# A change to a kernel

A Trainium2 kernel in raw Bass. Each change is traced through the code before it is run; then its result is given, and at the end why.

## The inputs

From the reference program:

~~~python
kernel_name = 'mk_vit_tower_d1_tok_img768_r4_f00210'
~~~

The reference program's inputs, by name, type and shape:

~~~text
x: float32 [16, 3, 64, 64]
L0_tok_W0: float32 [64, 48]
L0_tok_b0: float32 [64]
L0_tok_W1: float32 [64, 192]
L0_tok_b1: float32 [64]
L0_tok_W2: float32 [64, 768]
L0_tok_b2: float32 [64]
L0_tok_Wf: float32 [192, 192]
L0_tok_bf: float32 [192]
L0_tok_idx0: int32 [4096]
L0_tok_idx1: int32 [1024]
L0_tok_idx2: int32 [256]
L0_attn_W_attn: float32 [192, 576]
L0_attn_b_attn: float32 [576]
L0_attn_W_proj: float32 [192, 192]
L0_attn_b_proj: float32 [192]
L0_ffn_weights_in: float32 [21, 192]
L0_ffn_weights_out: float32 [21, 192]
~~~

## The kernel

This version passes the check below. Parts that the changes do not touch are left out, as marked.

~~~python
import concourse.bass as bass
from concourse import mybir
from contextlib import ExitStack
B, CH, IMG = 16, 3, 64
GP, EMB = 16, 64
D = 3 * EMB
S = IMG * IMG // GP
P = 128
TT = S // P
NT = B * TT
H, HS = 12, 16
HALF = D // 2
F0, F1, F2 = CH, 4 * CH, 16 * CH
T1, T2 = S // 4, S // 16
NODES = 21
NCO = 32
# ... lines 17 to 23 stand in the diff
    def __init__(self, pair, off):
        self.pair, self.off = pair, off
        number = off if isinstance(pair, int) else None
        self.first, self.second, self.last = number == 0, number == 1, number == B - 1
    def __add__(self, n):
        return Image(self.pair, self.off + n)
    def __sub__(self, n):
        return Image(self.pair, self.off - n)
# ... lines 32 to 38 stand in the diff
    ACT = mybir.ActivationFunctionType
    AX = mybir.AxisListType
    ctx = ExitStack()
    with ctx:
        def sb(name, shape, dt=fp32):
            return ctx.enter_context(nc.sbuf_tensor(name, shape, dt))
# ... lines 45 to 54 stand in the diff
        WFS = sb("WFS", [EMB, 3, D])
        WA = sb("WA", [HALF, 2, 3 * D])
        WP = sb("WP", [HALF, 2, D])
        WIN = sb("WIN", [HALF, 2, NODES])
# ... lines 59 to 69 left out
        HT = sb("HT", [P, NT, D])
# ... lines 71 to 74 left out
        RSTD = sb("RSTD", [P, NT])
        NMR = sb("NMR", [P, NT])
        XN = sb("XN", [P, TT, D])
# ... lines 78 to 87 stand in the diff
        ONT = sb("ONT", [HALF, 2, S])
        H2 = sb("H2", [P, TT, D])
        MV2 = sb("MV2", [P, TT, 2])
        ST2 = sb("ST2", [P, TT, 6])
        CO = sb("CO", [P, NT, NCO])
        with ExitStack() as early:
# ... lines 94 to 99 left out
            G1T = tok("G1T", [HALF, 2, B, T1])
            G2T = tok("G2T", [F2, GP, B, T2])
            E1 = tok("E1", [EMB, B * T1])
            E2 = tok("E2", [EMB, B * T2])
# ... lines 104 to 111 stand in the diff
        LG = sb("LG", [P, NT, NODES])
        GE = sb("GE", [P, NT, NODES])
        SG = sb("SG", [P, NT, NODES])
# ... lines 115 to 119 left out
        BANK = [ctx.enter_context(nc.psum_tensor(f"bank{i}", [P, 512], fp32)) for i in range(8)]
        ld_idx, ld_const, ld_interp, ld_z2 = sem("ld_idx"), sem("ld_const"), sem("ld_interp"), sem("ld_z2")
        g2_in, g1_in = sem("g2_in"), sem("g1_in")
        g1r_ok, g0r_ok = sem("g1r_ok"), sem("g0r_ok")
        g0_in = [sem(f"g0_in{t}") for t in range(TT)]
        pe_a, pe_d = sem("pe_a"), sem("pe_d")
        act_a, dve_d = sem("act_a"), sem("dve_d")
        va_init = sem("va_init")
        stat, var_ok, sd_ok, rstd_ok, nmr_ok = sem("stat"), sem("var_ok"), sem("sd_ok"), sem("rstd_ok"), sem("nmr_ok")
        xn_ok, xt_ps, xnt_ok, qk_ps, p0_ok, r_ok, p1_ok, p2_ok = [
            sem(n) for n in ("xn_ok", "xt_ps", "xnt_ok", "qk_ps", "p0_ok", "r_ok", "p1_ok", "p2_ok")]
        stored, stacked = sem("stored"), sem("stacked")
# ... lines 132 to 138 stand in the diff
        x2_ok, x2t_ps, x2t_ok, lg_ps, lg_ok, ge_ok, tree = [
            sem(n) for n in ("x2_ok", "x2t_ps", "x2t_ok", "lg_ps", "lg_ok", "ge_ok", "tree")]
# ... lines 141 to 147 stand in the diff
        MA, MB = 6, 7
        block = ctx.enter_context(nc.Block())
        @block.sync
        def _(sp):
            for t, src in ((I2, ix2), (I1, ix1), (I0, ix0)):
                sp.dma_start(t[:, :], src).then_inc(ld_idx, 16)
            sp.dma_start(ID[:, :], identf).then_inc(ld_const, 16)
            sp.dma_start(W2S[:, :, :], w2t.rearrange("(g f) e -> f g e", g=GP)).then_inc(ld_const, 16)
            sp.dma_start(W1S[:, :, :], w1t.rearrange("(g f) e -> f g e", g=2)).then_inc(ld_const, 16)
            sp.dma_start(WFS[:, :, :], wft.rearrange("(l e) o -> e l o", l=3)).then_inc(ld_const, 16)
            sp.dma_start(W0S[:, :], w0).then_inc(ld_const, 16)
            sp.dma_start(BC[:, :], bcol).then_inc(ld_const, 16)
            for t, src in ((BFB, bf), (BV, bv), (BP, bp)):
                sp.dma_start(t[:, :], src.rearrange("(a n) -> a n", a=1).broadcast_to([P, D])).then_inc(ld_const, 16)
            sp.dma_start(LH[GP * F0:P, :, :].rearrange("k (b t) n -> k b (t n)", b=B),
                         interp.rearrange("k (a n) -> k a n", a=1).broadcast_to([T2 + T1, B, S])).then_inc(ld_interp, 16)
            sp.dma_start(BQK[:, :], bqk).then_inc(ld_const, 16)
            sp.dma_start(WA[:, :, :], wa.rearrange("(k p) n -> p k n", k=2)).then_inc(ld_const, 16)
            sp.dma_start(WP[:, :, :], wp.rearrange("(k p) n -> p k n", k=2)).then_inc(ld_const, 16)
            sp.dma_start(WIN[:, :, :], wint.rearrange("(k p) n -> p k n", k=2)).then_inc(ld_const, 16)
# ... lines 168 to 175 stand in the diff
                sp.dma_start(RH[GP * F0:GP * F0 + T2, b, :], Z2[r:r + T2, b // 8, :]).then_inc(ld_z2, 16)
            def restack(b, par):
                def fixed(value):
                    return value if isinstance(value, int) else sp.snap(value)
                image, part0, part12 = fixed(b.count(1)), fixed(b.count(2, 2)), fixed(b.count(1, 1))
                in_dram = fixed(b.count(16 * PARTS, 16 * PARTS))
                for n, (ready, value) in enumerate(((p0_ok, part0), (p1_ok, part12), (p2_ok, part12))):
                    sp.wait_ge(ready, value)
# ... lines 184 to 194 stand in the diff
                for par in range(2):
                    restack(Image(i, 2 + par), par)
            for k in range(NT // 4):
                sp.wait_ge(o_ok, 2 * k + 2)
                sp.dma_start(out[4 * k * P:(4 * k + 4) * P, :].rearrange("(t p) d -> p t d", p=P),
                             OUTS[:, 2 * (k % 2):2 * (k % 2) + 2, :].rearrange("p a (t d) -> p (a t) d", d=D)).then_inc(out_ok[k % 2], 16)
            for n in range(2):
                sp.wait_ge(out_ok[n], 16 * (NT // 8))
        @block.gpsimd
        def _(pool):
            pool.wait_ge(ld_idx, 48)
            for j in range(2):
                pool.indirect_dma_start(G2[:, j, :], None, x2, bass.IndirectOffsetOnAxis(ap=I2[:, j:j + 1], axis=0)).then_inc(g2_in, 16)
            for j in range(GP // 2):
                pool.indirect_dma_start(G1[:, j, :], None, x1, bass.IndirectOffsetOnAxis(ap=I1[:, j:j + 1], axis=0)).then_inc(g1_in, 16)
            for t in range(TT):
                for g in range(GP):
                    j = t * GP + g
                    pool.indirect_dma_start(G0[:, t, g, :], None, x0, bass.IndirectOffsetOnAxis(ap=I0[:, j:j + 1], axis=0)).then_inc(g0_in[t], 16)
            for i in range(2):
                pool.memset(VA[i][:, :, :, HS:32], 0.0).then_inc(va_init, 1)
# ... lines 216 to 230 stand in the diff
            job = 0
            def a_bank():
                return BANK[job % 4]
            for b in range(B):
                act.wait_ge(pe_a, job + 1)
                nc.scalar.copy(G2T[:, :, b, :], a_bank()[0:F2, 0:2 * P].rearrange("f (g t) -> f g t", t=T2)).then_inc(act_a, 1)
# ... lines 237 to 241 left out
            nc.scalar.copy(Z2[:, :, :], a_bank()[:, 0:2 * D].rearrange("p (a d) -> p a d", a=2)).then_inc(act_a, 1)
# ... lines 243 to 248 left out
            nc.scalar.copy(RH[0:GP * F0, :, :], C0[:, :].rearrange("p (a d) -> p a d", a=1).broadcast_to([GP * F0, B, D])).then_inc(act_a, 1)
# ... lines 250 to 258 left out
            def front(b):
                act.wait_ge(xt_ps, b.count(1, 1))
                nc.scalar.copy(XNT[:, :, :], BANK[MB][0:HALF, :].rearrange("p (k s) -> p k s", k=2)).then_inc(xnt_ok, 1)
            def first_part(b, w):
                act.wait_ge(qk_ps, b.count(2, w + 1))
                if w == 0 and not b.first:
                    act.wait_ge(stored, b.count(16 * PARTS))
                for m in range(2):
                    ins = nc.scalar.activation(PART[0][:, 2 * w + m, :], BANK[MB][0:HALF, m * S:(m + 1) * S],
                                               ACT.Identity, bias=BQK[:, 2 * w + m:2 * w + m + 1])
                ins.then_inc(p0_ok, 1)
            def outputs_t(b):
# ... lines 271 to 301 stand in the diff
            step(Image(0, 0), 0, True, False)
            with act.Fori(0, (B - 2) // 2) as i:
# ... lines 304 to 311 stand in the diff
                act.wait_ge(x2t_ps, k + 1)
                if k >= 4:
                    act.wait_ge(lg_ps, k - 3)
                nc.scalar.copy(X2T[k % 4][:, :, :], BANK[k % 2][0:HALF, 0:2 * P].rearrange("p (k s) -> p k s", k=2)).then_inc(x2t_ok, 1)
            act.wait_ge(lg_ok, NT // 8)
            nc.scalar.activation(GE[:, :, :], LG[:, :, :], ACT.Gelu).then_inc(ge_ok, 1)
            for k in range(NT):
# ... lines 319 to 321 left out
                nc.scalar.copy(COT[k % 4][:, :], BANK[k % 2][0:NCO, 0:P]).then_inc(cot_ok, 1)
        @block.vector
        def _(dve):
            dve.wait_ge(ld_const, 16 * N_CONST)
# ... lines 326 to 330 left out
            for q in range(4):
                dve.wait_ge(pe_d, job + 1)
                nc.vector.tensor_copy(G1T[:, :, 4 * q:4 * q + 4, :],
                                      d_bank()[0:HALF, :].rearrange("p (b g t) -> p g b t", b=4, g=2)).then_inc(dve_d, 1)
                job += 1
            dve.wait_ge(pe_d, job + 1)
            nc.vector.tensor_tensor(CB[:, :], d_bank()[:, 0:D], BFB[:, :], ALU.add).then_inc(dve_d, 1)
# ... lines 338 to 342 left out
            for q in range(B // 2):
                dve.wait_ge(pe_d, job + 1)
                nc.vector.tensor_tensor(RH[T1:P, 2 * q:2 * q + 2, :], d_bank()[T1:P, 0:2 * D].rearrange("p (b d) -> p b d", b=2),
                                        CB[T1:P, :].rearrange("p (a d) -> p a d", a=1).broadcast_to([T1, 2, D]), ALU.add).then_inc(dve_d, 1)
                job += 1
            done = 0
            for t in range(TT):
# ... lines 350 to 352 left out
                for q in range(B // 2):
                    dve.wait_ge(pe_d, job + 1)
                    view = HT[:, :, :].rearrange("p (b t) d -> p b t d", t=TT)[:, 2 * q:2 * q + 2, t, :]
                    nc.vector.tensor_copy(view, d_bank()[:, 0:2 * D].rearrange("p (b d) -> p b d", b=2)).then_inc(dve_d, 1)
                    job += 1
                    dve.wait_ge(dve_d, job)
                    for b in (2 * q, 2 * q + 1):
                        nc.vector.bn_stats(ST[:, TT * b + t, :], HT[:, TT * b + t, :]).then_inc(stat, 1)
# ... lines 361 to 364 left out
            def rstd(round_):
                nc.vector.tensor_scalar(VE[:, :], MV[:, :, 1], EPS, None, ALU.add).then_inc(var_ok, 1)
                dve.wait_ge(sd_ok, round_)
                nc.vector.reciprocal(RSTD[:, :], SD[:, :]).then_inc(rstd_ok, 1)
                dve.wait_ge(rstd_ok, round_)
# ... lines 370 to 376 stand in the diff
                for t in range(TT):
                    k = b.count(TT, t)
                    ins = nc.vector.tensor_scalar(XN[:, t, :], HT[:, bass.ds(k, 1), :].rearrange("p a d -> p (a d)"),
                                                  RSTD[:, bass.ds(k, 1)], NMR[:, bass.ds(k, 1)], ALU.mult, ALU.add)
# ... lines 381 to 393 stand in the diff
                    dve.wait_ge(p2_ok, b.count(1))
                for m in range(2):
                    ins = nc.vector.scalar_tensor_tensor(RES[:, 2 * w + m, :], BANK[MB][0:HALF, m * S:(m + 1) * S],
                                                         BQK[:, 2 * w + m:2 * w + m + 1], PART[0][:, 2 * w + m, :], ALU.add, ALU.subtract)
                ins.then_inc(r_ok, 1)
            def middle(b):
                dve.wait_ge(r_ok, b.count(2, 2))
                nc.vector.tensor_copy(PART[1][:, :, :], RES[:, :, :]).then_inc(p1_ok, 1)
            def values(b, par):
                dve.wait_ge(v_ps, b.count(1, 1))
                if not (b.first or b.second):
                    dve.wait_ge(av_ps, (b - 1).count(3))
                for t in range(TT):
                    ins = nc.vector.tensor_tensor(VA[par][:, t, :, 0:HS], BANK[MB][:, t * D:(t + 1) * D].rearrange("p (h d) -> p h d", h=H),
                                                  BV[:, :].rearrange("p (h d) -> p h d", h=H), ALU.add)
                ins.then_inc(v_ok, 1)
            def normalise(b, t):
                dve.wait_ge(t1_ps, b.count(2, t + 1))
                o = BANK[MA][:, 0:3 * P].rearrange("p (h c) -> p h c", h=H)
                nc.vector.reciprocal(RC[:, t, :], o[:, :, HS]).then_inc(rc_ok, 1)
# ... lines 414 to 426 stand in the diff
                nc.vector.tensor_tensor(H2[:, :, :], BANK[MA][:, 0:2 * D].rearrange("p (t d) -> p t d", t=2), hv, ALU.add).then_inc(h2_ok, 1)
                dve.wait_ge(h2_ok, b.count(2, 1))
                nc.vector.tensor_tensor(H2[:, :, :], H2[:, :, :], BP[:, :].rearrange("p (a d) -> p a d", a=1).broadcast_to([P, 2, D]),
                                        ALU.add).then_inc(h2_ok, 1)
                dve.wait_ge(h2_ok, b.count(2, 2))
# ... lines 432 to 438 left out
                nc.vector.tensor_scalar(MV[:, bass.ds(b.count(TT), TT), :], MV2[:, :, :], 1.0, None, ALU.mult).then_inc(mvh_ok, 1)
            def step(b, par, has_front, has_back):
                if has_front:
                    norm(b + 1)
# ... lines 443 to 466 stand in the diff
            norm(Image(0, 0))
            rest(Image(0, 0), 0)
            rest(Image(0, 0), 1)
# ... lines 470 to 482 left out
            for k in range(NT):
                if k >= 4:
                    dve.wait_ge(x2t_ps, k - 3)
                nc.vector.tensor_scalar(X2[:, k % 4, :], HT[:, k, :], RSTD[:, k:k + 1], NMR[:, k:k + 1], ALU.mult, ALU.add).then_inc(x2_ok, 1)
                if k % 8 == 7 and k > 8:
                    g = k // 8 - 1
                    dve.wait_ge(lg_ps, 8 * (g + 1))
                    nc.vector.tensor_copy(LG[:, 8 * g:8 * g + 8, :], BANK[4 + g % 2][:, 0:8 * NODES].rearrange("p (t n) -> p t n", t=8)).then_inc(lg_ok, 1)
            g = NT // 8 - 1
            dve.wait_ge(lg_ps, NT)
            nc.vector.tensor_copy(LG[:, 8 * g:8 * g + 8, :], BANK[4 + g % 2][:, 0:8 * NODES].rearrange("p (t n) -> p t n", t=8)).then_inc(lg_ok, 1)
# ... lines 494 to 503 left out
            for lo, hi in ((0, 1), (1, 3), (3, 7), (7, 10)):
                kids = RE[:, :, 2 * lo + 1:2 * hi + 1].rearrange("p t (n c) -> p t n c", c=2)
                nc.vector.tensor_tensor(kids[:, :, :, 0], RE[:, :, lo:hi], NS[:, :, lo:hi], ALU.mult).then_inc(tree, 1)
# ... lines 507 to 511 left out
            nc.vector.tensor_tensor(CO[:, :, 21:32], RE[:, :, 10:21], GE[:, :, 10:21], ALU.mult).then_inc(tree, 1)
# ... lines 513 to 515 left out
            nc.vector.tensor_tensor(kids[:, :, :, 0], QQ[:, :, :], NS[:, :, 0:10], ALU.mult).then_inc(co_ok, 1)
            nc.vector.tensor_tensor(kids[:, :, :, 1], QQ[:, :, :], SG[:, :, 0:10], ALU.mult).then_inc(co_ok, 1)
# ... lines 518 to 524 left out
        def _(pe):
# ... lines 526 to 536 left out
            for b in range(B):
                bank = a_bank()
# ... lines 539 to 542 left out
            bank = a_bank()
# ... lines 544 to 549 left out
            for q in range(4):
                bank = d_bank()
# ... lines 552 to 556 left out
            bank = a_bank()
# ... lines 558 to 562 left out
            nc.tensor.matmul(d_bank()[:, 0:D], BC[:, 0:1].broadcast_to([EMB, P]), WFS[:, 0, :], start=True, stop=True).then_inc(pe_d, 1)
# ... lines 564 to 567 left out
            for c in range(2):
                bank = a_bank()
# ... lines 570 to 575 left out
            for q in range(B // 2):
                bank = d_bank()
# ... lines 578 to 582 left out
            for t in range(TT):
                pe.wait_ge(g0r_ok, t + 1)
                for q in range(4):
                    bank = a_bank()
# ... lines 587 to 595 left out
                for q in range(B // 2):
                    bank = d_bank()
# ... lines 598 to 602 left out
                    jd += 1
            pe.wait_ge(act_a, 29)
            pe.wait_ge(dve_d, 30)
# ... lines 606 to 612 stand in the diff
                ins.then_inc(xt_ps, 1)
            def qk(b, w):
                pe.wait_ge(xnt_ok, b.count(1, 1))
                if w == 1:
                    pe.wait_ge(r_ok, b.count(2, 1))
                for m in range(2):
                    for k in range(2):
                        ins = nc.tensor.matmul(BANK[MB][0:HALF, m * S:(m + 1) * S], WA[:, k, (2 * w + m) * HALF:(2 * w + m + 1) * HALF],
# ... lines 621 to 627 stand in the diff
                                               start=k == 0, stop=k == 1)
                ins.then_inc(v_ps, 1)
            def scores(b, par, u):
                n = SU * par + u
                if b.first:
                    if u >= 2:
                        pe.wait_ge(max_ok, u - 1)
# ... lines 635 to 684 stand in the diff
                    pe.wait_ge(ot_ok, b.count(2))
                if g == 0:
                    pe.wait_ge(v_ok, b.count(1, 1))
                bank = BANK[O_BANK[g // 2]]
                c = (g % 2) * S
                for j in range(4):
                    nc.tensor.matmul(bank[32 * j:32 * j + 32, c:c + S], VA[par][:, 0, 4 * g + j, :],
                                     PT[:, 3 * g + j // 2, (j % 2) * S:(j % 2 + 1) * S], start=True, stop=False, skip_group_check=True)
                for j in range(4):
                    ins = nc.tensor.matmul(bank[32 * j:32 * j + 32, c + P:c + S], VA[par][:, 1, 4 * g + j, :],
                                           PT[:, 3 * g + 2, j * P:(j + 1) * P], start=False, stop=True, skip_group_check=True)
                ins.then_inc(av_ps, 1)
            def out_t(b, t):
                pe.wait_ge(ot_ok, b.count(2, 2))
                if t == 1:
# ... lines 700 to 705 stand in the diff
            def on_t(b):
                pe.wait_ge(on_ok, b.count(2, 2))
                for k in range(2):
                    for t in range(TT):
                        ins = nc.tensor.transpose(BANK[MA][0:HALF, k * S + t * P:k * S + (t + 1) * P], ON[:, t, k * HALF:(k + 1) * HALF], ID[:, :])
                ins.then_inc(t2_ps, 1)
            def project(b):
                pe.wait_ge(ont_ok, b.count(1, 1))
                for t in range(TT):
                    for k in range(2):
# ... lines 716 to 757 stand in the diff
            v_proj(Image(0, 0))
            pe.wait_ge(v_ok, 1)
            step(Image(0, 0), 0, True, False)
            with pe.Fori(0, (B - 2) // 2) as i:
                step(Image(i, 1), 1, True, True)
# ... lines 763 to 768 stand in the diff
            on_t(last)
            project(last)
# ... lines 771 to 788 left out
            def output(k):
# ... lines 790 to 792 left out
                ins = nc.tensor.matmul(BANK[4 + (k // 2) % 2][:, (k % 2) * D:(k % 2 + 1) * D], COT[k % 4][:, :], WEX[:, :], start=True, stop=True)
                if k % 2:
# ... lines 795 to 801 stand in the diff
                nc.tensor.transpose(BANK[k % 2][0:NCO, 0:P], CO[:, k, :], ID[:, :]).then_inc(cot_ps, 1)
                if k >= 1:
# ... lines 804 to 815 left out
def kernel(x, L0_tok_W0, L0_tok_b0, L0_tok_W1, L0_tok_b1, L0_tok_W2, L0_tok_b2, L0_tok_Wf, L0_tok_bf,
# ... lines 817 to 821 left out
    x = np.asarray(x)
    def patches(p):
# ... lines 824 to 838 stand in the diff
        "ix1": i1.reshape(T1, 2, GP // 2).transpose(1, 0, 2).reshape(P, GP // 2),
        "ix2": i2.reshape(T2, 2, GP // 2).transpose(2, 0, 1).reshape(P, 2),
# ... lines 841 to 855 stand in the diff
    nc = bacc.Bacc("TRN2", target_bir_lowering=False, num_devices=1)
    args = [nc.dram_tensor(n, a.shape, mybir.dt.from_np(a.dtype), kind="ExternalInput").ap() for n, a in arrays.items()]
    out = nc.dram_tensor("out", (B * S, D), mybir.dt.float32, kind="ExternalOutput").ap()
    parts = nc.dram_tensor("parts", (B, PARTS, 4, HALF, S), mybir.dt.bfloat16, kind="Internal").ap()
# ... lines 860 to 862 left out
~~~

## The check

Each version is built for the chip and then run in the instruction-level simulator with its race detector on. The run must end, and the outputs must be finite and agree with the reference within bounds. A version can fail by a data race, a semaphore race, a deadlock, NaN or inf, wrong values, a read of memory that it has not written, or a refusal by the build. The simulator fills memory that was never written with NaN and refuses most reads of bytes that still belong to an earlier tile.

## Change 1, to the kernel above

~~~diff
--- before.py
+++ after.py
@@ -17,7 +17,9 @@
 EPS = 1e-5
 PARTS = 3
 KQ = 6 * HS
-NM = 2 * H
+KM = KQ + 2
+G = 3
+HG = H // G
 SU = 9
 SCALE = 0.25
 class Image:
@@ -32,7 +34,7 @@
     def count(self, per, more=0):
         return self.pair * (2 * per) + (self.off * per + more)
 def vit_tower_kernel(nc, x0, x1, x2, ix0, ix1, ix2, w0, w1t, w2t, wft, bcol, bf,
-                     wa, bqk, bv, wp, bp, wint, wext, identf, identb, maskq, maskk, sel, interp,
+                     wa, bqk, bv, wp, bp, wint, wext, identf, identb, maskq, interp,
                      out, parts):
     fp32, bf16, i32 = mybir.dt.float32, mybir.dt.bfloat16, mybir.dt.int32
     ALU = mybir.AluOpType
@@ -45,10 +47,9 @@
         def sem(name):
             return ctx.enter_context(nc.semaphore(name))
         ID = sb("ID", [P, P])
+        CARRY = sb("CARRY", [1, 2])
         IDB = sb("IDB", [P, P], bf16)
         MASKQ = sb("MASKQ", [P, 4, P], bf16)
-        MASKK = sb("MASKK", [P, 4, P], bf16)
-        SEL = sb("SEL", [NM, H, P], bf16)
         W0S = sb("W0S", [EMB, GP * F0])
         W1S = sb("W1S", [HALF, 2, EMB])
         W2S = sb("W2S", [F2, GP, EMB])
@@ -78,10 +79,12 @@
         XNT = sb("XNT", [HALF, 2, S])
         PART = [sb(f"PART{i}", [HALF, 4, S], bf16) for i in range(PARTS)]
         RES = sb("RES", [HALF, 4, S])
+        QS = [sb(f"QS{i}", [KM, H, S], bf16) for i in range(2)]
+        KS = [sb(f"KS{i}", [KM, H, S], bf16) for i in range(2)]
         VA = [sb(f"VA{i}", [P, TT, H, 32]) for i in range(2)]
         MX = sb("MX", [P, TT, H])
-        MP = sb("MP", [P, TT, 2, H], bf16)
-        MT = sb("MT", [NM, S], bf16)
+        MP = sb("MP", [P, G, TT, 2, HG], bf16)
+        MT = sb("MT", [2 * HG, G, S], bf16)
         OT = sb("OT", [P, 3, S])
         RC = sb("RC", [P, TT, H])
         ON = sb("ON", [P, TT, D])
@@ -104,8 +107,6 @@
             Z2 = tok("Z2", [P, 2, D])
             LH = tok("LH", [P, NT, P])
             RH = tok("RH", [P, B, D])
-        QS = [sb(f"QS{i}", [KQ, H, S], bf16) for i in range(2)]
-        KS = [sb(f"KS{i}", [KQ, H, S], bf16) for i in range(2)]
         PT = sb("PT", [P, SU, 512])
         X2 = sb("X2", [P, 4, D])
         X2T = [sb(f"X2T{i}", [HALF, 2, P]) for i in range(4)]
@@ -132,7 +133,7 @@
         v_ps, v_ok = sem("v_ps"), sem("v_ok")
         s_ps, max_ok, mh_ok, mp_ok, mt_ps, mt_ok = [
             sem(n) for n in ("s_ps", "max_ok", "mh_ok", "mp_ok", "mt_ps", "mt_ok")]
-        st_ps, exp_ok, av_ps, ot_ok = sem("st_ps"), sem("exp_ok"), sem("av_ps"), sem("ot_ok")
+        st_ps, exp_ok, av_ps, ot_ok, m_in, cut_ok, carried = [sem(n) for n in ("st_ps", "exp_ok", "av_ps", "ot_ok", "m_in", "cut_ok", "carried")]
         t1_ps, rc_ok, on_ok, t2_ps, ont_ok, pj_ps, h2_ok = [
             sem(n) for n in ("t1_ps", "rc_ok", "on_ok", "t2_ps", "ont_ok", "pj_ps", "h2_ok")]
         st2_ok, mv2_ok, mvh_ok = sem("st2_ok"), sem("mv2_ok"), sem("mvh_ok")
@@ -141,7 +142,7 @@
         co_ok, cot_ps, cot_ok, o_ps, o_ok = [
             sem(n) for n in ("co_ok", "cot_ps", "cot_ok", "o_ps", "o_ok")]
         out_ok = [sem(f"out_ok{n}") for n in range(2)]
-        N_CONST = 18
+        N_CONST = 16
         S_BANK = [0, 1]
         T_BANK = [2, 3]
         O_BANK = [4, 5]
@@ -168,8 +169,6 @@
             sp.dma_start(WEX[:, :], wext).then_inc(ld_const, 16)
             sp.dma_start(IDB[:, :], identb).then_inc(ld_const, 16)
             sp.dma_start(MASKQ[:, :, :], maskq.rearrange("q (a k) -> q a k", a=1).broadcast_to([P, 4, P])).then_inc(ld_const, 16)
-            sp.dma_start(MASKK[:, :, :], maskk.rearrange("q (a k) -> q a k", a=1).broadcast_to([P, 4, P])).then_inc(ld_const, 16)
-            sp.dma_start(SEL[:, :, :], sel).then_inc(ld_const, 16)
             sp.wait_ge(act_a, 18)
             for b in range(B):
                 r = (b % 8) * T2
@@ -184,11 +183,14 @@
                     sp.dma_start(parts[bass.ds(image, 1), n, :, :, :].rearrange("a m p s -> p (a m) s"),
                                  PART[n][:, :, :]).then_inc(stored, 16)
                 sp.wait_ge(stored, in_dram)
-                view = parts[bass.ds(image, 1), :, :, :, :].rearrange("a n (w m) p s -> (a n) w (m p) s", w=2)
-                for r, (pq, pk) in enumerate(((0, 0), (0, 1), (0, 2), (1, 0), (1, 1), (2, 0))):
-                    for dst, w, n in ((QS[par], 0, pq), (KS[par], 1, pk)):
-                        sp.dma_start(dst[r * HS:(r + 1) * HS, :, :],
-                                     view[n, w, :, :].rearrange("(h d) s -> d h s", h=H)).then_inc(stacked, 16)
+                view = parts[bass.ds(image, 1), :, :, :, :].rearrange("a n (w m) p s -> (a n) w (m p s)", w=2)
+                for w, dst in ((0, QS[par]), (1, KS[par])):
+                    row = 0
+                    for n in (3, 2, 1):
+                        src = view[0:n, w, :] if w else view[3 - n:4 - n, w, :].broadcast_to([n, H * HS * S])
+                        sp.dma_start(dst[row:row + n * HS, :, :].rearrange("r h s -> r (h s)"),
+                                     src.rearrange("n (d c) -> n d c", d=HS)).then_inc(stacked, 16)
+                        row += n * HS
             for par in range(2):
                 restack(Image(0, par), par)
             with sp.Fori(0, (B - 2) // 2) as i:
@@ -216,15 +218,41 @@
             pool.wait_ge(va_init, 2)
             for i in range(2):
                 pool.memset(VA[i][:, :, :, HS:HS + 1], 1.0).then_inc(va_init, 1)
+                pool.wait_ge(va_init, 3 + 2 * i)
+                pool.memset(KS[i][KQ:KM, :, :], 1.0).then_inc(va_init, 1)
+                pool.wait_ge(va_init, 4 + 2 * i)
+            pool.memset(CARRY[:, :], 0.0).then_inc(va_init, 1)
             pool.memset(CO[:, :, 0:1], 0.0).then_inc(va_init, 1)
+            pool.wait_ge(va_init, 8)
             def low(b):
                 pool.wait_ge(p1_ok, b.count(1, 1))
                 pool.tensor_tensor(PART[2][:, :, :], RES[:, :, :], PART[1][:, :, :], ALU.subtract).then_inc(p2_ok, 1)
+            def causal(b, g):
+                for r in range(3):
+                    if r != 1:
+                        n = 2 * g + (r == 2)
+                        if not (b.first and n == 0):
+                            pool.wait_ge(carried, b.count(6, n))
+                        pool.wait_ge(exp_ok, b.count(SU, 3 * g + (2 if r == 0 else 3)))
+                        pool.tensor_tensor(CARRY[:, 1:2], CARRY[:, 0:1], CARRY[:, 0:1], ALU.add).then_inc(carried, 1)
+                    n = 2 if r < 2 else 4
+                    e = PT[:, 3 * g + r, :].rearrange("p (h q) -> p h q", h=n)[:, :, 0:P]
+                    pool.affine_select(out=e, in_=e, compare_op=ALU.is_ge, fill=0.0, base=0,
+                                       pattern=[[0, n], [1, P]], channel_multiplier=-1).then_inc(cut_ok, 1)
+            def step(b, has_front, has_back):
+                if has_back:
+                    causal(b - 1, 2)
+                if has_front:
+                    low(b + 1)
+                causal(b, 0)
+                causal(b, 1)
             low(Image(0, 0))
-            with pool.Fori(0, B // 2 - 1) as i:
-                for par in range(2):
-                    low(Image(i, 1 + par))
-            low(Image(0, B - 1))
+            step(Image(0, 0), True, False)
+            with pool.Fori(0, (B - 2) // 2) as i:
+                step(Image(i, 1), True, True)
+                step(Image(i, 2), True, True)
+            step(Image(0, B - 1), False, True)
+            causal(Image(0, B - 1), 2)
         @block.scalar
         def _(act):
             act.wait_ge(ld_const, 16 * N_CONST)
@@ -271,31 +299,48 @@
                 act.wait_ge(t2_ps, b.count(1, 1))
                 nc.scalar.copy(ONT[:, :, :], BANK[MA][0:HALF, :].rearrange("p (k s) -> p k s", k=2)).then_inc(ont_ok, 1)
             def out_group(b, late):
+                if not b.first and not late:
+                    act.wait_ge(t1_ps, b.count(2))
                 if late:
                     act.wait_ge(av_ps, b.count(3, 3))
                     nc.scalar.copy(OT[:, 2, :], BANK[O_BANK[1]][:, 0:S]).then_inc(ot_ok, 1)
                 else:
                     act.wait_ge(av_ps, b.count(3, 2))
                     nc.scalar.copy(OT[:, 0:2, :], BANK[O_BANK[0]][:, :].rearrange("p (g s) -> p g s", g=2)).then_inc(ot_ok, 1)
+            def exps(b, par, g):
+                for v in range(3 * g, 3 * g + 3):
+                    act.wait_ge(st_ps, b.count(SU, v + 1))
+                    if not b.first and v % 3 == 0:
+                        act.wait_ge(av_ps, (b - 1).count(3, g + 1))
+                    nc.scalar.activation(PT[:, v, :], BANK[T_BANK[(SU * par + v) % 2]][:, :], ACT.Exp, scale=SCALE).then_inc(exp_ok, 1)
+            def maxima(b, par, g):
+                act.wait_ge(mt_ps, b.count(G, g + 1))
+                bank = MA if g == 0 else MB
+                nc.scalar.copy(MT[:, g, :], BANK[bank][0:2 * HG, 0:S // 2].bitcast(bf16)).then_inc(mt_ok, 1)
+                act.wait_ge(mt_ok, b.count(G, g + 1))
+                for part in range(2):
+                    act.dma_start(QS[par][KQ + part:KQ + part + 1, HG * g:HG * (g + 1), :],
+                                  MT[HG * part:HG * (part + 1), g, :]).then_inc(m_in, 16)
             def step(b, par, has_front, has_back):
+                if has_front:
+                    front(b + 1)
+                if has_back:
+                    out_group(b - 1, False)
+                if has_front:
+                    first_part(b + 1, 0)
+                if has_back:
+                    exps(b - 1, 1 - par, 2)
+                maxima(b, par, 0)
+                if has_front:
+                    first_part(b + 1, 1)
                 if has_back:
                     out_group(b - 1, True)
-                if has_front:
-                    front(b + 1)
-                    first_part(b + 1, 0)
-                    first_part(b + 1, 1)
+                exps(b, par, 0)
+                maxima(b, par, 1)
                 if has_back:
                     outputs_t(b - 1)
-                act.wait_ge(mt_ps, b.count(1, 1))
-                nc.scalar.copy(MT[:, :], BANK[MB][0:NM, 0:S // 2].bitcast(bf16)).then_inc(mt_ok, 1)
-                for v in range(SU):
-                    act.wait_ge(st_ps, b.count(SU, v + 1))
-                    if has_back and v % 3 == 0:
-                        act.wait_ge(av_ps, (b - 1).count(3, v // 3 + 1))
-                    nc.scalar.activation(PT[:, v, :], BANK[T_BANK[(SU * par + v) % 2]][:, :], ACT.Exp, scale=SCALE).then_inc(exp_ok, 1)
-                if has_back:
-                    act.wait_ge(t1_ps, b.count(2))
-                out_group(b, False)
+                exps(b, par, 1)
+                maxima(b, par, 2)
             front(Image(0, 0))
             first_part(Image(0, 0), 0)
             first_part(Image(0, 0), 1)
@@ -304,8 +349,11 @@
                 step(Image(i, 1), 1, True, True)
                 step(Image(i, 2), 0, True, True)
             step(Image(0, B - 1), 1, False, True)
-            out_group(Image(0, B - 1), True)
-            outputs_t(Image(0, B - 1))
+            last = Image(0, B - 1)
+            out_group(last, False)
+            exps(last, 1, 2)
+            out_group(last, True)
+            outputs_t(last)
             act.wait_ge(var_ok, 2)
             nc.scalar.activation(SD[:, :], VE[:, :], ACT.Sqrt).then_inc(sd_ok, 1)
             for k in range(NT):
@@ -370,7 +418,7 @@
                 nc.vector.scalar_tensor_tensor(NMR[:, :], MV[:, :, 0], -1.0, RSTD[:, :], ALU.mult, ALU.mult).then_inc(nmr_ok, 1)
             dve.wait_ge(stat, 2 * NT)
             rstd(1)
-            dve.wait_ge(va_init, 4)
+            dve.wait_ge(va_init, 6)
             def norm(b):
                 if not b.first:
                     dve.wait_ge(xt_ps, b.count(1))
@@ -381,13 +429,14 @@
                 ins.then_inc(xn_ok, 1)
             def row_max(b, par, u):
                 dve.wait_ge(s_ps, b.count(SU, u + 1))
-                if u == 0 and not b.first:
-                    dve.wait_ge(mp_ok, b.count(1))
+                if u % 3 == 0 and not b.first:
+                    dve.wait_ge(mp_ok, (b - 1).count(G, u // 3 + 1))
                 bank = BANK[S_BANK[(SU * par + u) % 2]]
-                if u < 3:
-                    nc.vector.reduce_max(MX[:, 0, 4 * u:4 * u + 4], bank[:, :].rearrange("p (h k) -> p h k", h=4), AX.X).then_inc(max_ok, 1)
+                g, r = u // 3, u % 3
+                if r == 0:
+                    nc.vector.reduce_max(MX[:, 0, HG * g:HG * (g + 1)], bank[:, :].rearrange("p (h k) -> p h k", h=4), AX.X).then_inc(max_ok, 1)
                 else:
-                    nc.vector.reduce_max(MX[:, 1, 2 * (u - 3):2 * (u - 3) + 2], bank[:, :].rearrange("p (h k) -> p h k", h=2), AX.X).then_inc(max_ok, 1)
+                    nc.vector.reduce_max(MX[:, 1, HG * g + 2 * r - 2:HG * g + 2 * r], bank[:, :].rearrange("p (h k) -> p h k", h=2), AX.X).then_inc(max_ok, 1)
             def rest(b, w):
                 dve.wait_ge(p0_ok, b.count(2, w + 1))
                 if w == 0 and not b.first:
@@ -414,13 +463,14 @@
                 dve.wait_ge(rc_ok, b.count(2, t + 1))
                 nc.vector.tensor_tensor(ON[:, t, :].rearrange("p (h c) -> p h c", h=H), o[:, :, 0:HS],
                                         RC[:, t, :].rearrange("p (h a) -> p h a", a=1).broadcast_to([P, H, HS]), ALU.mult).then_inc(on_ok, 1)
-            def minus_max(b):
-                dve.wait_ge(max_ok, b.count(SU, SU))
+            def minus_max(b, g):
+                dve.wait_ge(max_ok, b.count(SU, 3 * g + 3))
                 if not b.first:
-                    dve.wait_ge(mt_ps, b.count(1))
-                nc.vector.tensor_scalar(MP[:, :, 0, :], MX[:, :, :], -1.0, None, ALU.mult).then_inc(mh_ok, 1)
-                dve.wait_ge(mh_ok, b.count(1, 1))
-                nc.vector.scalar_tensor_tensor(MP[:, :, 1, :], MX[:, :, :], -1.0, MP[:, :, 0, :], ALU.mult, ALU.subtract).then_inc(mp_ok, 1)
+                    dve.wait_ge(mt_ps, (b - 1).count(G, g + 1))
+                mx = MX[:, :, HG * g:HG * (g + 1)]
+                nc.vector.tensor_scalar(MP[:, g, :, 0, :], mx, -1.0, None, ALU.mult).then_inc(mh_ok, 1)
+                dve.wait_ge(mh_ok, b.count(G, g + 1))
+                nc.vector.scalar_tensor_tensor(MP[:, g, :, 1, :], mx, -1.0, MP[:, g, :, 0, :], ALU.mult, ALU.subtract).then_inc(mp_ok, 1)
             def residual(b):
                 dve.wait_ge(pj_ps, b.count(1, 1))
                 hv = HT[:, bass.ds(b.count(TT), TT), :]
@@ -443,24 +493,26 @@
                 row_max(b, par, 0)
                 row_max(b, par, 1)
                 row_max(b, par, 2)
-                if has_back:
-                    normalise(b - 1, 0)
+                minus_max(b, 0)
+                if has_front:
+                    rest(b + 1, 0)
                 row_max(b, par, 3)
-                if has_front:
-                    rest(b + 1, 0)
-                row_max(b, par, 4)
-                if has_back:
-                    normalise(b - 1, 1)
-                row_max(b, par, 5)
                 if has_front:
                     rest(b + 1, 1)
                     middle(b + 1)
+                row_max(b, par, 4)
+                if has_back:
+                    normalise(b - 1, 0)
+                row_max(b, par, 5)
+                minus_max(b, 1)
+                if has_back:
+                    normalise(b - 1, 1)
                 row_max(b, par, 6)
                 row_max(b, par, 7)
+                if has_front:
+                    values(b + 1, 1 - par)
                 row_max(b, par, 8)
-                minus_max(b)
-                if has_front:
-                    values(b + 1, 1 - par)
+                minus_max(b, 2)
                 if has_back:
                     residual(b - 1)
             dve.wait_ge(nmr_ok, 1)
@@ -606,7 +658,7 @@
             def xn_t(b):
                 pe.wait_ge(xn_ok, b.count(1, 1))
                 if not (b.first or b.second):
-                    pe.wait_ge(mt_ok, (b - 1).count(1))
+                    pe.wait_ge(mt_ok, (b - 2).count(G, G))
                 for k in range(2):
                     for t in range(TT):
                         ins = nc.tensor.transpose(BANK[MB][0:HALF, k * S + t * P:k * S + (t + 1) * P], XN[:, t, k * HALF:(k + 1) * HALF], ID[:, :])
@@ -621,7 +673,10 @@
                                                XNT[:, k, :], start=k == 0, stop=k == 1)
                 ins.then_inc(qk_ps, 1)
             def v_proj(b):
-                pe.wait_ge(r_ok, b.count(2, 2))
+                if b.first:
+                    pe.wait_ge(r_ok, 2)
+                else:
+                    pe.wait_ge(mt_ok, (b - 1).count(G, 2))
                 for t in range(TT):
                     for k in range(2):
                         ins = nc.tensor.matmul(BANK[MB][:, t * D:(t + 1) * D], XNT[:, k, t * P:(t + 1) * P], WA[:, k, 2 * D:3 * D],
@@ -635,50 +690,54 @@
                 else:
                     pe.wait_ge(max_ok, b.count(SU, u - 1))
                 bank = BANK[S_BANK[n % 2]]
-                if u < 3:
-                    for j in range(4):
-                        h = 4 * u + j
-                        nc.tensor.matmul(bank[:, j * P:(j + 1) * P], QS[par][:, h, 0:P], KS[par][:, h, 0:P], start=j == 0, stop=False)
+                g, r = u // 3, u % 3
+                if r == 0:
+                    for j in range(HG):
+                        h = HG * g + j
+                        nc.tensor.matmul(bank[:, j * P:(j + 1) * P], QS[par][0:KQ, h, 0:P], KS[par][0:KQ, h, 0:P], start=j == 0, stop=False)
                     nc.tensor.matmul(bank[:, :], IDB[:, :], MASKQ[:, :, :].rearrange("p a k -> p (a k)"), start=False, stop=True).then_inc(s_ps, 1)
                 else:
                     for j in range(2):
-                        h = 2 * (u - 3) + j
-                        nc.tensor.matmul(bank[:, j * S:(j + 1) * S], QS[par][:, h, P:S], KS[par][:, h, :], start=j == 0, stop=False)
+                        h = HG * g + 2 * (r - 1) + j
+                        nc.tensor.matmul(bank[:, j * S:(j + 1) * S], QS[par][0:KQ, h, P:S], KS[par][0:KQ, h, :], start=j == 0, stop=False)
                     nc.tensor.matmul(bank[:, :].rearrange("p (h k) -> p h k", h=2)[:, :, P:S], IDB[:, :], MASKQ[:, 0:2, :],
                                      start=False, stop=True).then_inc(s_ps, 1)
-            def max_t(b):
-                pe.wait_ge(mp_ok, b.count(1, 1))
-                if not b.last:
+            def max_t(b, g):
+                pe.wait_ge(mp_ok, b.count(G, g + 1))
+                bank = MA if g == 0 else MB
+                if g == 0 and not (b.first or b.second):
+                    pe.wait_ge(h2_ok, (b - 1).count(2))
+                if g == 1 and not b.last:
+                    pe.wait_ge(r_ok, b.count(2, 4))
+                if g == 2 and not b.last:
                     pe.wait_ge(v_ok, b.count(1, 2))
+                if g > 0 and b.last:
+                    pe.wait_ge(mt_ok, b.count(G, 0 if g == 1 else 2))
                 for t in range(TT):
-                    ins = nc.tensor.transpose(BANK[MB][0:NM, t * P // 2:(t + 1) * P // 2].bitcast(bf16), MP[:, t, :, :].rearrange("p a h -> p (a h)"), IDB[:, :])
+                    ins = nc.tensor.transpose(BANK[bank][0:2 * HG, t * P // 2:(t + 1) * P // 2].bitcast(bf16),
+                                              MP[:, g, t, :, :].rearrange("p a h -> p (a h)"), IDB[:, :])
                 ins.then_inc(mt_ps, 1)
             def scores_t(b, par, v):
-                n = SU * par + v
                 if b.first:
                     if v >= 2:
                         pe.wait_ge(exp_ok, v - 1)
                 else:
                     pe.wait_ge(exp_ok, b.count(SU, v - 1))
-                bank = BANK[T_BANK[n % 2]]
+                bank = BANK[T_BANK[(SU * par + v) % 2]]
                 g, r = v // 3, v % 3
+                if r == 0:
+                    pe.wait_ge(m_in, b.count(G * 32, 32 * (g + 1)))
                 if r < 2:
-                    hs = [4 * g + 2 * r, 4 * g + 2 * r + 1]
-                    for j, h in enumerate(hs):
-                        nc.tensor.matmul(bank[:, j * S:(j + 1) * S], KS[par][:, h, 0:P], QS[par][:, h, :], start=j == 0, stop=False)
-                    for j, h in enumerate(hs):
-                        nc.tensor.matmul(bank[:, j * S:(j + 1) * S], SEL[:, h, :], MT[:, :], start=False, stop=False)
-                    nc.tensor.matmul(bank[:, :].rearrange("p (h k) -> p h k", h=2)[:, :, 0:P], IDB[:, :], MASKK[:, 0:2, :],
-                                     start=False, stop=True).then_inc(st_ps, 1)
+                    for j in range(2):
+                        h = HG * g + 2 * r + j
+                        ins = nc.tensor.matmul(bank[:, j * S:(j + 1) * S], KS[par][:, h, 0:P], QS[par][:, h, :], start=j == 0, stop=j == 1)
                 else:
-                    for j in range(4):
-                        h = 4 * g + j
-                        nc.tensor.matmul(bank[:, j * P:(j + 1) * P], KS[par][:, h, P:S], QS[par][:, h, P:S], start=j == 0, stop=False)
-                    for j in range(4):
-                        nc.tensor.matmul(bank[:, j * P:(j + 1) * P], SEL[:, 4 * g + j, :], MT[:, P:S], start=False, stop=False)
-                    nc.tensor.matmul(bank[:, :], IDB[:, :], MASKK[:, :, :].rearrange("p a k -> p (a k)"), start=False, stop=True).then_inc(st_ps, 1)
+                    for j in range(HG):
+                        h = HG * g + j
+                        ins = nc.tensor.matmul(bank[:, j * P:(j + 1) * P], KS[par][:, h, P:S], QS[par][:, h, P:S], start=j == 0, stop=j == HG - 1)
+                ins.then_inc(st_ps, 1)
             def weighted(b, par, g):
-                pe.wait_ge(exp_ok, b.count(SU, 3 * g + 3))
+                pe.wait_ge(cut_ok, b.count(SU, 3 * g + 3))
                 if g == 0 and not b.first:
                     pe.wait_ge(ot_ok, (b - 1).count(2, 1))
                 if g == 2 and not b.first:
@@ -700,6 +759,8 @@
                     pe.wait_ge(on_ok, b.count(2, 1))
                 elif b.last:
                     pe.wait_ge(h2_ok, b.count(2))
+                else:
+                    pe.wait_ge(mt_ok, b.count(G, G + 1))
                 for g in range(3):
                     ins = nc.tensor.transpose(BANK[MA][:, g * P:(g + 1) * P], OT[:, g, t * P:(t + 1) * P], ID[:, :])
                 ins.then_inc(t1_ps, 1)
@@ -716,42 +777,48 @@
                         ins = nc.tensor.matmul(BANK[MA][:, t * D:(t + 1) * D], ONT[:, k, t * P:(t + 1) * P], WP[:, k, :], start=k == 0, stop=k == 1)
                 ins.then_inc(pj_ps, 1)
             def step(b, par, has_front, has_back):
-                pe.wait_ge(stacked, (b + 1).count(12 * 16))
+                pe.wait_ge(stacked, b.count(6 * 16, 6 * 16))
                 scores(b, par, 0)
+                scores(b, par, 1)
+                if has_front:
+                    xn_t(b + 1)
+                if has_back:
+                    weighted(b - 1, 1 - par, 1)
+                scores(b, par, 2)
+                if has_front:
+                    qk(b + 1, 0)
+                if has_back:
+                    for v in range(6, 9):
+                        scores_t(b - 1, 1 - par, v)
+                max_t(b, 0)
+                if has_front:
+                    qk(b + 1, 1)
                 if has_back:
                     weighted(b - 1, 1 - par, 2)
-                scores(b, par, 1)
-                if has_front:
-                    xn_t(b + 1)
-                scores(b, par, 2)
+                scores(b, par, 3)
+                scores(b, par, 4)
                 if has_back:
                     out_t(b - 1, 0)
-                scores(b, par, 3)
-                if has_front:
-                    qk(b + 1, 0)
-                scores(b, par, 4)
+                scores(b, par, 5)
+                for v in range(2):
+                    scores_t(b, par, v)
                 if has_back:
                     out_t(b - 1, 1)
-                scores(b, par, 5)
-                if has_front:
-                    qk(b + 1, 1)
+                scores_t(b, par, 2)
+                max_t(b, 1)
+                if has_back:
+                    on_t(b - 1)
                 scores(b, par, 6)
-                if has_back:
-                    on_t(b - 1)
                 scores(b, par, 7)
+                if has_front:
+                    v_proj(b + 1)
                 scores(b, par, 8)
-                if has_front:
-                    v_proj(b + 1)
                 if has_back:
                     project(b - 1)
-                max_t(b)
-                pe.wait_ge(mt_ok, b.count(1, 1))
-                for v in range(6):
+                for v in range(3, 6):
                     scores_t(b, par, v)
                 weighted(b, par, 0)
-                for v in range(6, 9):
-                    scores_t(b, par, v)
-                weighted(b, par, 1)
+                max_t(b, 2)
             xn_t(Image(0, 0))
             qk(Image(0, 0), 0)
             qk(Image(0, 0), 1)
@@ -763,6 +830,9 @@
                 step(Image(i, 2), 0, True, True)
             step(Image(0, B - 1), 1, False, True)
             last = Image(0, B - 1)
+            weighted(last, 1, 1)
+            for v in range(6, 9):
+                scores_t(last, 1, v)
             weighted(last, 1, 2)
             out_t(last, 0)
             out_t(last, 1)
@@ -795,7 +865,7 @@
                     ins.then_inc(o_ps, 1)
             pe.wait_ge(co_ok, 2)
             pe.wait_ge(lg_ok, NT // 8)
-            pe.wait_ge(va_init, 5)
+            pe.wait_ge(va_init, 8)
             for k in range(NT):
                 if k >= 2:
                     pe.wait_ge(cot_ok, k - 1)
@@ -824,15 +894,14 @@
         h = IMG // p
         t = x.reshape(B, CH, h, p, h, p).transpose(2, 4, 0, 3, 5, 1)
         return t.reshape(h * h, B * p * p * CH)
+    def by_width(a):
+        return a.reshape(a.shape[:-1] + (2, H, HS)).swapaxes(-1, -2).reshape(a.shape)
+    w_attn, b_attn = np.asarray(L0_attn_W_attn), np.asarray(L0_attn_b_attn)
     i0, i1, i2 = (np.asarray(i) for i in (L0_tok_idx0, L0_tok_idx1, L0_tok_idx2))
     wout = np.asarray(L0_ffn_weights_out)
     bf16 = mybir.dt.np(mybir.dt.bfloat16)
     tri = np.tril(np.ones((P, P), bool))
     masked = np.float32(-2.0 ** 126)
-    select = np.zeros((NM, H, P), np.float32)
-    for part in range(2):
-        for h in range(H):
-            select[part * H + h, h, :] = 1
     arrays = {
         "x0": patches(1), "x1": patches(2), "x2": patches(4),
         "ix0": i0.reshape(TT, P, GP).transpose(1, 0, 2).reshape(P, TT * GP),
@@ -841,15 +910,13 @@
         "w0": np.asarray(L0_tok_W0), "w1t": np.asarray(L0_tok_W1).T, "w2t": np.asarray(L0_tok_W2).T,
         "wft": np.asarray(L0_tok_Wf).T, "bcol": np.stack([np.asarray(v) for v in (L0_tok_b0, L0_tok_b1, L0_tok_b2)], 1),
         "bf": np.asarray(L0_tok_bf),
-        "wa": np.asarray(L0_attn_W_attn), "bqk": np.asarray(L0_attn_b_attn)[:2 * D].reshape(4, HALF).T,
-        "bv": np.asarray(L0_attn_b_attn)[2 * D:],
+        "wa": np.concatenate([by_width(w_attn[:, :2 * D]), w_attn[:, 2 * D:]], 1), "bqk": by_width(b_attn[:2 * D]).reshape(4, HALF).T,
+        "bv": b_attn[2 * D:],
         "wp": np.asarray(L0_attn_W_proj), "bp": np.asarray(L0_attn_b_proj),
         "wint": np.asarray(L0_ffn_weights_in).T,
         "wext": wout[np.array(list(range(NODES)) + [NODES - 1] * (NCO - NODES))],
         "identf": np.eye(P, dtype=np.float32), "identb": np.eye(P, dtype=np.float32).astype(bf16),
         "maskq": np.where(tri, np.float32(0), masked).astype(bf16),
-        "maskk": np.where(tri.T, np.float32(0), masked).astype(bf16),
-        "sel": select.astype(bf16),
         "interp": np.concatenate([_interp(T2), _interp(T1)]),
     }
     arrays = {n: np.ascontiguousarray(a) for n, a in arrays.items()}
~~~

### Trace

1. Hunks in order.
- Constants: NM goes; KM=98, G=3, HG=4.
- Tensors: CARRY is added and MASKK and SEL removed. QS/KS grow to 98 rows and move ahead of the early block. MP becomes [P,3,2,2,4], MT [8,3,256].
- Semaphores m_in, cut_ok and carried are new; N_CONST is 16.
- SP: restack uses 6 DMAs on `stacked` per image.
- Pool: KS rows 96..97 set to 1.0, `causal` added, `step` added.
- ACT: `exps` and `maxima` per group, plus row DMAs into QS.
- DVE: row_max and minus_max per group.
- PE: max_t(b, g) in bank 6 or 7, scores_t without mask, weighted on cut_ok, new step order.
- Host: by_width.

2. Constants and space. Two constant DMAs go, and 18-2=16. QS/KS take 4 x 12x256x2 = 24576 bytes, no longer shared with the early tensors. The full total cannot be formed from the printed lines. What now aliases early memory is PT onward. PT is first written after st_ps, which PE signals only behind its `act_a, 29` and `dve_d, 30` waits.

3. Restack contents. by_width orders each 192-column half as (d, h), so `(m p s)` has 2x96x256 = 49152 = 16x12x256 elements, and `n (d c)` yields d with c=(h s). For n=3 the K parts are 0,1,2 against Q part 0; n=2: K 0,1 against Q 1; n=1: K 0 against Q 2. Rows are 48+32+16=96, the old six pairs. The source is [n,16,3072] and the destination [16n,3072]: equal element counts and order, different rank. Does the builder refuse that? No printed rule says it does. The row DMA is similar: [4,256] into [1,4,256], in the same order. This remains a small risk.

4. stacked. Six DMAs give 96, and PE waits `b.count(96, 96)`. Could image b+1's increments fill image b's wait? restack(b+1) needs p0_ok(b+1), hence qk(b+1) on PE, which follows the wait for b. No.

5. Overwrite of QS[par] by restack(b+1) while scores_t(b-1, 6..8) reads it. Restack needs both p0_ok values, so qk_ps of `qk(b + 1, 1)`, issued after those scores_t. The Trainium skill's TensorE page says matmuls complete in program order. Closed.

6. va_init. Values run 2; 3, wait 3; 4, wait 4; 5, wait; 6, wait; CARRY and CO reach 8, wait 8. DVE waits 6, when VA and both KS pairs are done. PE reads KS rows 96..97 only after m_in, which descends from mp_ok on DVE after that wait. The partition start of 96 is a quadrant boundary. PE's final wait of 8 covers CO.

7. Maxima path. The transpose of MP[:, g, t] gives row part*4+h; `MT[HG * part:HG * (part + 1), g, :]` goes to QS row 96+part, heads 4g..4g+3. Times KS=1 this adds -max as hi plus lo. ACT waits mt_ok before the DMA. MT slot g is rewritten at b+1 only after mt_ps(b+1,g); PE had waited m_in for (b,g) before that transpose, even for g=2, whose scores_t(b,6) precedes max_t(b+1,0). The QS rows' old readers (b-2) also precede mt_ps(b,0).

8. m_in shares one count: can group 1's DMAs satisfy group 0's wait at 32? `maxima(b, par, 1)` follows `exps(b, par, 0)`, which needs st_ps after PE passed that wait. Group 2 sits behind exps(b,1), and the next image's group 0 behind exps(b,2). Every wait requires all increments issued so far.

9. Bank 7. xn_t(b+1) waits mt_ok `(b - 2).count(G, G)` of its own argument, so 3 for image 2: group 2 of image 0 copied. qk w=0 waits xnt_ok, w=1 waits r_ok. max_t(b,1) waits r_ok 2b+4; v_proj(b+1) waits mt_ok 3b+2; max_t(b,2) waits v_ok b+2. The last image has mt_ok 45 and 47 in their place. Image 1's xn_t skips its wait, but v_ok 1 was already waited.

10. Bank 6. max_t(b,0) waits h2_ok 2(b-1), the residual of b-2; for b=1 the earlier reader is MT's copy, covered by PE's m_in wait. out_t(b-1,0) waits mt_ok 3(b-1)+4=3b+1. Then on_ok, ont_ok. For the last image h2_ok 30 covers residual(14).

11. Removed mask. exp now sees keys above the diagonal. affine_select keeps q-p>=0 with partition p=key; r<2 cuts queries 0..127 of two heads, r=2 cuts four heads' 128 queries. Fully visible columns are untouched. exp_ok waits 3g+2 and 3g+3 cover r=0,1 and r=2; cut_ok counts three per group. CARRY writes are ordered by carried 6b+n. Would unmasked exponents overflow? That needs a raw excess near 350 at scale 0.25; with layer-normed input that is unlikely.

12. PSUM flags in scores_t: j=0 starts, j=1 has start=False on other columns with bits cleared, so it overwrites. Column range j=0 gets no stop; that flag has no effect on hardware, and columns 0:P in `scores` r>0 were likewise read without one. T banks: v waits exp v-1, so v-2's bank is read.

13. PT, OT and VA reuse. exps(b,g) waits av_ps of (b-1,g), after Pool's cut. OT[:,0:2] waits t1_ps 2b. weighted(b,0) waits ot_ok 2(b-1)+1. values(b+1) waits av_ps 3b, covering image b-1. MX and MP wait mp_ok and mt_ps of the previous image's group.

14. Deadlock, middle step. PE: weighted(b-1,1) needs exps(b-1,1), done by ACT in the previous step. qk(b+1,0) needs front. scores_t(b-1,6..8) needs m_in 96 of that image; ACT's maxima(b-1,2) precedes front. ACT then does first_part 0 and exps 2. qk(b+1,1) needs DVE rest 0, after minus_max 0 and scores 2. weighted(b-1,2) needs causal(b-1,2), first in Pool's step. out_t needs late out_group, after maxima 0 and first_part 1, both already fed. max_t(b,1) needs row_max 5, after normalise(b-1,0), fed by out_t 0. normalise 1 is fed by out_t 1; v_proj needs maxima 1, after exps 0. weighted(b,0) needs causal(b,0) after low(b+1), fed by middle. First step: the back parts drop out. Last: the tail runs weighted 1, scores_t 6..8, weighted 2, matching ACT and Pool tails. No cycle.

15. Weighing: no fault found. The riskiest new access is the row DMA into QS from MT; `pe.wait_ge(m_in, b.count(G * 32, 32 * (g + 1)))` closes it. What remains is builder acceptance of the unequal-rank DMAs and the unseen space total. The forecast is a pass.

Verdict before the run: it passes the check (chance of passing: 80 in 100).

### Result

The version passed the check.

## Why change 1 passed

A near version failed with a data race:

~~~text
RaceCondition: Serialization hazard (Pool instruction with Q7 core 6 writing SBUF partitions 96-111 then Pool instruction with Q7 core 0 writing SBUF partitions 96-111): the earlier instruction is Pool instruction #49 and engine Pool is only synchronized with Pool instructions through #48 when the current instruction issues; two Q7 cores both reading, or both writing, the same 16 SBUF partitions at the same time can corrupt data and hang the Pool engine (seen on trn2 hardware). Make the Pool engine wait for the earlier instruction's completion before it issues the current one.
Earlier instruction:
[cut]
~~~

From that version to this one:

~~~diff
--- before.py
+++ after.py
@@ -48,4 +48,5 @@
             return ctx.enter_context(nc.semaphore(name))
         ID = sb("ID", [P, P])
+        CARRY = sb("CARRY", [1, 2])
         IDB = sb("IDB", [P, P], bf16)
         MASKQ = sb("MASKQ", [P, 4, P], bf16)
@@ -82,5 +83,4 @@
         KS = [sb(f"KS{i}", [KM, H, S], bf16) for i in range(2)]
         VA = [sb(f"VA{i}", [P, TT, H, 32]) for i in range(2)]
-        CARRY = sb("CARRY", [1, 2])
         MX = sb("MX", [P, TT, H])
         MP = sb("MP", [P, G, TT, 2, HG], bf16)
@@ -134,5 +134,5 @@
         s_ps, max_ok, mh_ok, mp_ok, mt_ps, mt_ok = [
             sem(n) for n in ("s_ps", "max_ok", "mh_ok", "mp_ok", "mt_ps", "mt_ok")]
-        st_ps, exp_ok, av_ps, ot_ok, m_in, cut_ok = [sem(n) for n in ("st_ps", "exp_ok", "av_ps", "ot_ok", "m_in", "cut_ok")]
+        st_ps, exp_ok, av_ps, ot_ok, m_in, cut_ok, carried = [sem(n) for n in ("st_ps", "exp_ok", "av_ps", "ot_ok", "m_in", "cut_ok", "carried")]
         t1_ps, rc_ok, on_ok, t2_ps, ont_ok, pj_ps, h2_ok = [
             sem(n) for n in ("t1_ps", "rc_ok", "on_ok", "t2_ps", "ont_ok", "pj_ps", "h2_ok")]
@@ -219,5 +219,7 @@
             for i in range(2):
                 pool.memset(VA[i][:, :, :, HS:HS + 1], 1.0).then_inc(va_init, 1)
+                pool.wait_ge(va_init, 3 + 2 * i)
                 pool.memset(KS[i][KQ:KM, :, :], 1.0).then_inc(va_init, 1)
+                pool.wait_ge(va_init, 4 + 2 * i)
             pool.memset(CARRY[:, :], 0.0).then_inc(va_init, 1)
             pool.memset(CO[:, :, 0:1], 0.0).then_inc(va_init, 1)
@@ -229,6 +231,9 @@
                 for r in range(3):
                     if r != 1:
+                        n = 2 * g + (r == 2)
+                        if not (b.first and n == 0):
+                            pool.wait_ge(carried, b.count(6, n))
                         pool.wait_ge(exp_ok, b.count(SU, 3 * g + (2 if r == 0 else 3)))
-                        pool.tensor_tensor(CARRY[:, 1:2], CARRY[:, 0:1], CARRY[:, 0:1], ALU.add)
+                        pool.tensor_tensor(CARRY[:, 1:2], CARRY[:, 0:1], CARRY[:, 0:1], ALU.add).then_inc(carried, 1)
                     n = 2 if r < 2 else 4
                     e = PT[:, 3 * g + r, :].rearrange("p (h q) -> p h q", h=n)[:, :, 0:P]
~~~

The place that could most easily break is the Pool start-up. `pool.memset(VA[i][:, :, :, HS:HS + 1], 1.0)` covers 128 partitions from 0, so core 6 writes 96-111. `pool.memset(KS[i][KQ:KM, :, :], 1.0)` starts at 96 and has two partitions, so core 0 writes there. Cores are counted from the operand's start partition, which agrees with the message's core 0 on partitions 96-111. Consecutive Pool instructions do not hold the cores back from each other, as the Trainium skill's GPSIMD reference says.

Between them stands `pool.wait_ge(va_init, 3 + 2 * i)`: 3, then 5. After each KS memset, `pool.wait_ge(va_init, 4 + 2 * i)` waits for 4, then 6. The first 4 guards the reverse order, core 0 on KS[0] before core 6 on VA[1].

The near version lacks these four waits. Its message says core 6, then core 0, both writing 96-111, unsynchronised with #49. That fits a VA ones memset followed by its KS memset, likely the i=0 pair; the cut message does not name them. The deciding rule, that two cores must not both write the same 16 partitions at once, comes from the message and is real on trn2. Later printed Pool compute operands start at partition 0, those of the CARRY and CO memsets behind the wait for 6 and the rest behind `pool.wait_ge(va_init, 8)`. The added `carried` waits and the move of CARRY do not concern this pair.

The trace in hindsight. The forecast was right. Step 6 came nearest: it recounts correctly as 3, 4, 5, 6, then 8, and lists the waits that matter. It used them only for DVE and PE readers and for the legality of start 96; it never asked which Q7 core writes partition 96, so the riskiest place closed without its reason. Step 15 chose the `m_in` wait as the key line instead.

Step 3's unequal-rank DMAs and step 2's unformed space total rested on unprinted behaviour or lines; the pass settles both for build and simulator. Step 11's "unlikely" overflow was a guess, settled only for the test's inputs.

To carry over. When a Pool compute instruction starting at a partition other than 0 is added, map the Q7 cores from its start and require a completion wait or an explicit drain between it and each Pool instruction, neighbouring or not, in which a different core writes the same 16 partitions that it writes, or reads the same 16 that it reads.
